# A change to a kernel

A Trainium2 kernel in raw Bass. Each change is traced through the code before it is run; then its result is given, and at the end why.

## The inputs

From the reference program:

~~~python
kernel_name = 'mk_gnn_ffn_d1_gnn_r64_5c7ece'
~~~

The reference program's inputs, by name, type and shape:

~~~text
x: float32 [20000, 256]
src: int32 [10000]
dst: int32 [10000]
edge_attr_3: float32 [10000, 3]
edge_attr_8: float32 [10000, 8]
L0_gnn_fc_w1: float32 [8, 64]
L0_gnn_fc_w2: float32 [64, 320]
L0_gnn_lin_w0: float32 [64, 64]
L0_gnn_lin_w1: float32 [64, 64]
L0_ffn_gate_w: float32 [256, 8]
L0_ffn_gate_b: float32 [8]
L0_ffn_w1: float32 [8, 256, 1024]
L0_ffn_b1: float32 [8, 1024]
L0_ffn_w2: float32 [8, 1024, 256]
L0_ffn_b2: float32 [8, 256]
~~~

## The kernel

This version passes the check below. Parts that the changes do not touch are left out, as marked.

~~~python
from contextlib import ExitStack
import numpy as np
import concourse.bass as bass
from concourse import mybir
ALU = mybir.AluOpType
ACT = mybir.ActivationFunctionType
AX = mybir.AxisListType
F32 = mybir.dt.float32
F32R = mybir.dt.float32r
BF16 = mybir.dt.bfloat16
I32 = mybir.dt.int32
U32 = mybir.dt.uint32
P = 128
D = 256
MUL = 64
NN, NE = 20000, 10000
GT = 4
GR = GT * P
NG = -(-NN // GR)
NT = NG * GT
ROWS = NG * GR
EG = -(-NE // GR)
# ... lines 23 to 33 stand in the diff
        grown = {}
        for blocks, tokens in least_tokens.items():
            for own in range(LEAST_TILES, ET + 1):
                needed = tokens + (P * (own - 1) + 1 if own > LEAST_TILES else 0)
                total = blocks + own // BT + 1
                if needed <= NN:
                    grown[total] = min(needed, grown.get(total, NN))
        least_tokens = grown
    return max(least_tokens)
NB = most_blocks()
NST = NB * BT
CODE = 47 * P
EPS = 1e-5
LARGEST = float(np.finfo(np.float32).max)
class Chain:
    def __init__(self, engine, sem, spare=None):
        self.engine, self.sem, self.base, self.n, self.spare = engine, sem, 0, 0, spare
    def apart(self):
        self.engine.sem_inc(self.spare, 1)
    def mark(self, ins):
        ins.then_inc(self.sem, 1)
        self.n += 1
        return ins
    def wait(self, back=0):
        self.engine.wait_ge(self.sem, self.base + (self.n - back))
    def link(self, ins):
        self.mark(ins)
        self.wait()
        if self.spare is not None:
            self.apart()
    def enter(self, base):
        self.base, self.n = base, 0
class Constants:
    def __init__(self, ctx, nc, io):
        self.io = io
        self.tiles = {}
        for name, shape in (
            ("ident", [P, P]),
            ("gate_w", [P, 2, NEXP]),
            ("gate_b", [P, NEXP]),
            ("valid", [P, NT]),
            ("code", [P, NT]),
            ("falling", [P, NEXP]),
            ("thresholds", [P, ET]),
            ("before", [P, P]),
            ("iota", [P, 256]),
            ("ones_row", [P, NT]),
            ("write_counts", [1, EG]),
            ("b1", [P, NEXP, HID // P]),
        ):
            self.tiles[name] = ctx.enter_context(nc.sbuf_tensor(f"c_{name}", shape, F32))
        self.loaded = ctx.enter_context(nc.semaphore("constants_loaded"))
    def load(self, sp):
        for name, tile in self.tiles.items():
            sp.dma_start(tile[:], self.io[name]).then_inc(self.loaded, 16)
    def wait(self, engine):
        engine.wait_ge(self.loaded, 16 * len(self.tiles))
    def __getitem__(self, name):
        return self.tiles[name]
def edge_and_node_block(nc, io, x1, shared, rows_in, constants):
# ... lines 94 to 104 left out
    with ExitStack() as ctx:
        def sb(name, shape, dt=F32):
            return ctx.enter_context(nc.sbuf_tensor(name, shape, dt))
        def ps(name, shape, dt=F32):
            return ctx.enter_context(nc.psum_tensor(name, shape, dt))
        def sem(name):
            return ctx.enter_context(nc.semaphore(name))
# ... lines 112 to 236 left out
        def _(sp):
# ... lines 238 to 297 left out
            constants.wait(sp)
# ... lines 299 to 392 left out
        def _(act):
            def rows_by_direction(g, tiles):
                for t in tiles:
# ... lines 396 to 398 left out
                if GT - 1 in tiles:
# ... lines 400 to 527 left out
        def _(v):
            chain = Chain(v, dve_step)
            tt, ts = nc.vector.tensor_tensor, nc.vector.tensor_scalar
# ... lines 531 to 545 left out
            def own_node_rstd(n):
                m = CT * len(BATCHES[n])
                stt = nc.vector.scalar_tensor_tensor
                v.wait_ge(node_mv_ready, BATCHES[n][-1] + 1)
                chain.link(ts(own_var[:, :m], node_mv[n % 2][:, :m, 1], EPS, None, ALU.add))
                chain.link(ts(own_bits[:, :m], own_var[:, :m].bitcast(I32), 1, None, ALU.logical_shift_right))
                chain.link(ts(own_root[:, :m].bitcast(I32), own_bits[:, :m], -1.0, float(MAGIC), ALU.mult, ALU.add))
                for i in range(3):
                    chain.link(stt(out=own_t[:, :m], in0=own_root[:, :m], scalar=-0.5, in1=own_var[:, :m], op0=ALU.mult,
                                   op1=ALU.mult))
                    chain.link(tt(own_u[:, :m], own_t[:, :m], own_root[:, :m], ALU.mult))
                    if i < 2:
                        chain.link(stt(out=own_root[:, :m], in0=own_u[:, :m], scalar=1.5, in1=own_root[:, :m],
# ... lines 559 to 562 left out
            def node_coefs(n):
# ... lines 564 to 567 left out
                ts(node_scale[n % 4][:, :m], node_rstd[n % 2][:, :m], 1.0, None, ALU.add)
# ... lines 569 to 593 left out
            def receivers(g):
# ... lines 595 to 598 left out
                for t in range(GT):
                    ins = nc.vector.scalar_tensor_tensor(
                        out=same[h][t][:], in0=dst_row[h][:, t * P:],
                        scalar=dst_f[:, GT * g + t:GT * g + t + 1], in1=upper[:, :GR - t * P],
                        op0=ALU.is_equal, op1=ALU.mult, accum_out=later[:, t:t + 1])
                ins.then_inc(same_ready, 1)
                v.wait_ge(same_ready, g + 1)
                chain.link(nc.vector.scalar_tensor_tensor(
                    out=pick[:], in0=later[:], scalar=1.0, in1=dst_less_trash[:, GT * g:GT * (g + 1)],
                    op0=ALU.is_equal, op1=ALU.mult))
                tt(upd_row[:, GT * g:GT * (g + 1)], pick[:], trash[:, GT * g:GT * (g + 1)], ALU.add).then_inc(row_ready, 1)
            def messages(g, between=None):
# ... lines 611 to 621 left out
                chain.mark(tt(tmp_d[:], xv[:, :, 1, :, 0], xv[:, :, 2, :, 1], ALU.add))
                chain.mark(tt(tmp_e[:], xs[:, :, 0], w(0), ALU.mult))
                chain.mark(tt(vec(tmp_b), xv[:, :, 0], w3(2), ALU.mult))
                chain.mark(tt(vec(tmp_c), xs[:, :, 1:4].rearrange("p t j u -> p t u j"), w3(1), ALU.mult))
                chain.wait(3)
                chain.mark(tt(tmp_f[:], tmp_d[:], xv[:, :, 3, :, 2], ALU.add))
                for i in range(3):
                    a, b = (i + 1) % 3, (i + 2) % 3
                    chain.mark(tt(vec(tmp_a)[:, :, :, i], xv[:, :, b + 1, :, a], xv[:, :, a + 1, :, b],
# ... lines 631 to 633 left out
                chain.wait(3)
                chain.mark(tt(tmp_d[:], tmp_f[:], w(3), ALU.mult))
                chain.wait(1)
                tt(vec(tmp_h), vec(tmp_a), w3(4), ALU.mult).then_inc(w_taken, 1)
                chain.mark(tt(tmp_g[:], tmp_b[:], tmp_c[:], ALU.add))
                chain.wait(1)
                chain.mark(tt(msg[h][:, :, :, 0], tmp_e[:], tmp_d[:], ALU.add))
                v.wait_ge(w_taken, g + 1)
                chain.wait(1)
                tt(msg[h][:, :, :, 1:], vec(tmp_g), vec(tmp_h), ALU.add).then_inc(msg_ready, 1)
            def step(g):
                receivers(g)
                if g + 2 < STEPS:
                    messages(g, 2 * g + 4)
                    node_coefs(BATCH[2 * g + 2])
                    node_statistics(2 * g + 5)
                else:
                    if g + 2 == STEPS:
                        node_coefs(BATCH[NC - 1])
                    messages(g)
                for n in range(EG):
                    if statistics_step(n) == g:
                        edge_statistics(n)
                for n in range(EG):
                    if coefs_step(n) == g:
                        edge_coefs(n)
# ... lines 660 to 665 left out
            def overlapping_writes():
                constants.wait(v)
# ... lines 668 to 672 left out
            def directions():
                stt = nc.vector.scalar_tensor_tensor
                chain.link(ts(root_bits[:], edge_len[:].bitcast(I32), 1, None, ALU.logical_shift_right))
                chain.link(ts(root[:].bitcast(I32), root_bits[:], -1.0, float(MAGIC), ALU.mult, ALU.add))
                for _ in range(4):
                    chain.link(stt(out=root_t[:], in0=root[:], scalar=-0.5, in1=edge_len[:], op0=ALU.mult, op1=ALU.mult))
                    chain.link(tt(root_u[:], root_t[:], root[:], ALU.mult))
                    chain.link(stt(out=root[:], in0=root_u[:], scalar=1.5, in1=root[:], op0=ALU.add, op1=ALU.mult))
                chain.link(tt(root_t[:], edge_len[:], root[:], ALU.mult))
                chain.link(ts(root_u[:], root_t[:], 1e-9, None, ALU.add))
# ... lines 683 to 688 left out
            chain.link(ts(edge_vec[:], edge_vec[:], 3 ** 0.5, None, ALU.mult))
            directions()
            v.wait_ge(tables_in, 96)
            for n, f in enumerate((2 ** -0.5, 3 ** -0.5, 3 ** -0.5, 6 ** -0.5, 6 ** -0.5)):
                ins = ts(fc2[:, n * MUL:(n + 1) * MUL], fc2[:, n * MUL:(n + 1) * MUL], f / 8, None, ALU.mult)
# ... lines 694 to 698 left out
            chain.link(ts(last_chunk[:], last_row[:], (CT * P).bit_length() - 1, None, ALU.logical_shift_right))
            ts(chunks_col[:], last_chunk[:], 1.0, float(NC), ALU.add, ALU.min).then_inc(chunks_ready, 1)
# ... lines 701 to 703 left out
            ts(lin[:], lin[:], 1 / (16 * 8), None, ALU.mult).then_inc(lin_scaled, 1)
# ... lines 705 to 713 left out
            for g in range(EG):
                step(g)
                if g == 1:
                    overlapping_writes()
def routing_block(nc, io, x1, shared, rows_in, idx_row, put_row, first_block, first_wide, weights, constants):
# ... lines 719 to 726 left out
    with ExitStack() as ctx:
        def sb(name, shape, dt=F32):
            return ctx.enter_context(nc.sbuf_tensor(name, shape, dt))
        def ps(name, shape, dt=F32):
            return ctx.enter_context(nc.psum_tensor(name, shape, dt))
        def sem(name):
            return ctx.enter_context(nc.semaphore(name))
        stats = sb("stats", [P, NT, 6])
        half_gap = sb("half_gap", [P, CC])
        square = sb("square", [P, CC])
        spread = sb("spread", [P, CC])
        inverse = sb("inverse", [P, CC])
        centre = sb("centre", [P, NT])
        stat = sb("stat", [P, NT, 4])
        power = sb("power", [P, CC])
        power_sum = sb("power_sum", [P, NT])
        put_trash = sb("put_trash", [P, BT + NST])
        row_bits = sb("row_bits", [P, NST + 2 * BT], I32)
        tile_bits = sb("tile_bits", [P, NST + 2 * BT], I32)
        ident = constants["ident"]
        gate_w = constants["gate_w"]
        gate_b = constants["gate_b"]
        mean_of = sb("mean_of", [P, P])
        centred = sb("centred", [P, 2, NEXP])
        gate_parts = sb("r_gate_parts", [P, 2, 2, NEXP], F32R)
        raw_logits = sb("raw_logits", [P, NT, 2 * NEXP])
        logits = sb("logits", [P, NT, NEXP])
        below = sb("below", [P, NT, NEXP])
        valid = constants["valid"]
        code = constants["code"]
        falling = constants["falling"]
        thresholds = constants["thresholds"]
        before_f = constants["before"]
        before = sb("before", [P, P], BF16)
        ones = sb("ones", [P, P], BF16)
        ones_row = constants["ones_row"]
        iota = constants["iota"]
        iota_q = sb("iota_q", [P, NST, Q], BF16)
        code_b = sb("code_b", [P, NT], BF16)
        falling_b = sb("falling_b", [P, NEXP], BF16)
        best = sb("best", [P, NT])
        is_best = sb("is_best", [P, NT, NEXP], BF16)
        score = sb("score", [P, NT, NEXP], BF16)
        first = sb("first", [P, NT], BF16)
        chosen = sb("chosen", [P, NT, NEXP], BF16)
        upto = sb("upto", [P, NEXP, NT])
        place = sb("place", [P, NT, NEXP])
        packed = sb("packed", [P, NT])
        packed_i = sb("packed_i", [P, NT], I32)
        rank_i = sb("rank_i", [P, NT], I32)
        high_i = sb("high_i", [P, NT], I32)
        low_i = sb("low_i", [P, NT], I32)
        upto_end = sb("upto_end", [P, NEXP])
        more = sb("more", [P, NEXP, ET])
# ... lines 781 to 788 stand in the diff
        narrow = sb("narrow", [P, NEXP])
        begin_narrow = sb("begin_narrow", [P, NEXP])
        begin_high = sb("begin_high", [P, NEXP])
        begin_tile = sb("begin_tile", [P, NT])
# ... lines 793 to 799 stand in the diff
        slot_tile = sb("slot_tile", [P, NT], BF16)
        slot_row = sb("slot_row", [P, NT], BF16)
        slot_code = sb("slot_code", [P, NST], I32)
        empty = sb("empty", [P, NST])
        rows = shared[:].rearrange("p (g t d) -> p g t d", t=GT, d=D)
        with ExitStack() as of_load:
            def load_sb(name, shape, dt=F32):
                return of_load.enter_context(nc.sbuf_tensor(name, shape, dt))
            xt_hi = [load_sb(f"xt_hi{h}", [P, 2, GR], F32R) for h in range(2)]
            xt_lo = [load_sb(f"xt_lo{h}", [P, 2, GR], F32R) for h in range(2)]
            lt = [load_sb(f"lt{h}", [2 * NEXP, GR]) for h in range(2)]
        quarters = shared[:].bitcast(BF16).rearrange("p (n b r q) -> p n b r q", n=4, r=P, q=Q)
        in_row = [quarters[:, h] for h in range(2)]
        in_code = [quarters[:, 2 + h] for h in range(2)]
        in_tile = [sb(f"in_tile{h}", [P, V // Q, NST, Q], BF16) for h in range(2)]
        banks = ps("banks", [P, 8, 512])
        ps_t = [banks[:, 2 * h:2 * h + 2] for h in range(2)]
        ps_l = [banks[:, 4 + h] for h in range(2)]
        ps_lt = [banks[:2 * NEXP, 6 + h] for h in range(2)]
        ps_mean = banks[:, 7]
        ps_place = banks[:, 0:3].rearrange("p b c -> p (b c)")
        ps_total = banks[:, 3:6].rearrange("p b c -> p (b c)")
        ps_code = banks[:, 6]
        step_dve = sem("step_dve")
        step_pool = sem("step_pool")
        mean_ready = sem("mean_ready")
        mean_summed = sem("mean_summed")
        stats_ready = sem("stats_ready")
        coef_ready = sem("r_coef_ready")
        shift_ready = sem("shift_ready")
        in_code_act = sem("in_code_act")
        zeroed = sem("zeroed")
        below_ready = sem("below_ready")
        power_ready = sem("power_ready")
        prob_kept = sem("prob_kept")
        stat_out = sem("stat_out")
        trash_in = sem("trash_in")
        turned = sem("turned")
        gate_ready = sem("r_gate_ready")
        lt_ready = sem("lt_ready")
        lt_taken = sem("lt_taken")
        xt_act = sem("xt_act")
        xt_dve = sem("xt_dve")
        logits_ready = sem("logits_ready")
        logits_taken = sem("logits_taken")
        scaled_ready = sem("scaled_ready")
        chosen_ready = sem("chosen_ready")
        counted = sem("counted")
        ones_ready = sem("ones_ready")
        slots_ready = sem("slots_ready")
        in_row_ready = sem("in_row_ready")
# ... lines 851 to 873 left out
        def _(pool):
            chain = Chain(pool, step_pool)
            tt, ts = nc.gpsimd.tensor_tensor, nc.gpsimd.tensor_scalar
            def coefs(n):
                t = slice(CC * n, CC * (n + 1))
                pool.wait_ge(stats_ready, CG * (n + 1))
                chain.mark(tt(half_gap[:], stats[:, t, 1], stats[:, t, 4], ALU.subtract))
                chain.mark(tt(spread[:], stats[:, t, 2], stats[:, t, 5], ALU.add))
                chain.wait(1)
                chain.mark(tt(square[:], half_gap[:], half_gap[:], ALU.mult))
                chain.wait(1)
                chain.mark(ts(spread[:], spread[:], 4 / D, 4 * EPS, ALU.mult, ALU.add))
                chain.wait()
                chain.link(tt(spread[:], spread[:], square[:], ALU.add))
                chain.link(tt(inverse[:], spread[:], power[:], ALU.pow))
                ts(stat[:, t, 0], inverse[:], 2.0, None, ALU.mult).then_inc(coef_ready, 1)
                pool.wait_ge(coef_ready, n + 1)
            def shifts():
                chain.link(tt(centre[:], stats[:, :, 1], stats[:, :, 4], ALU.add))
                chain.link(tt(centre[:], centre[:], stat[:, :, 0], ALU.mult))
                ts(stat[:, :, 1], centre[:], -0.5, None, ALU.mult).then_inc(shift_ready, 1)
# ... lines 895 to 1019 left out
        def _(v):
            chain = Chain(v, step_dve)
            tt, ts, stt, red = (nc.vector.tensor_tensor, nc.vector.tensor_scalar,
                                nc.vector.scalar_tensor_tensor, nc.vector.tensor_reduce)
            def statistics(g):
                v.wait_ge(rows_in[g % U], 16 * (g // U + 1))
                for t in range(GT):
                    ins = nc.vector.bn_stats(stats[:, GT * g + t], rows[:, g % U, t])
                ins.then_inc(stats_ready, 1)
            def turned_half(g):
                v.wait_ge(xt_act, g + 1)
                if g >= 2:
                    v.wait_ge(lt_ready, g - 1)
                tt(xt_lo[g % 2][:], ps_t[g % 2], xt_hi[g % 2][:].bitcast(F32), ALU.subtract).then_inc(xt_dve, 1)
            nc.vector.memset(mean_of[:], 1 / D).then_inc(mean_ready, 1)
            nc.vector.tensor_copy(before[:], before_f[:])
            nc.vector.tensor_copy(iota_q[:], iota[:, :NST].unsqueeze(2).broadcast_to([P, NST, Q]))
            nc.vector.tensor_copy(code_b[:], code[:])
            nc.vector.tensor_copy(falling_b[:], falling[:])
            nc.vector.memset(stat[:, :, 3], 0.0).then_inc(zeroed, 1)
            v.wait_ge(mean_summed, 1)
            chain.link(tt(centred[:], gate_w[:], ps_mean[:, :NEXP].unsqueeze(1).broadcast_to([P, 2, NEXP]),
                          ALU.subtract))
            chain.link(nc.vector.tensor_copy(gate_parts[:, :, 0], centred[:]))
            tt(gate_parts[:, :, 1], centred[:], gate_parts[:, :, 0].bitcast(F32), ALU.subtract).then_inc(gate_ready, 1)
            statistics(0)
            for g in range(NG):
                if g + 1 < NG:
                    statistics(g + 1)
                turned_half(g)
            def over_experts(x):
                return x.unsqueeze(2).broadcast_to([P, NT, NEXP])
            def over_tokens(x):
                return x[:].unsqueeze(1).broadcast_to([P, NT, NEXP])
            v.wait_ge(scaled_ready, NCO)
            chain.link(red(best[:], logits[:], AX.X, ALU.max))
            chain.link(tt(is_best[:], logits[:], over_experts(best[:]), ALU.is_equal))
            chain.link(tt(score[:], is_best[:], over_tokens(falling_b), ALU.mult))
            chain.link(red(first[:], score[:], AX.X, ALU.max))
            chain.mark(tt(chosen[:], score[:], over_experts(first[:]), ALU.is_equal))
            chain.wait()
            tt(chosen[:, NN // P:], chosen[:, NN // P:],
               valid[:, NN // P:].unsqueeze(2).broadcast_to([P, NT - NN // P, NEXP]),
               ALU.mult).then_inc(chosen_ready, 1)
            tt(below[:], logits[:], over_experts(best[:]), ALU.subtract).then_inc(below_ready, 1)
            totals = ps_total[:, :NEXP * NT].rearrange("p (t e) -> p t e", e=NEXP)
            passed = ps_place[:, :NEXP * NT].rearrange("p (t e) -> p t e", e=NEXP)
            v.wait_ge(counted, 1)
            for e in range(NEXP):
                ins = nc.vector.tensor_tensor_scan(upto[:, e], ones_row[:], totals[:, :, e], 0.0, ALU.mult, ALU.add)
            chain.link(ins)
            chain.link(nc.vector.tensor_copy(upto_end[:], upto[:, :, NT - 1]))
            chain.link(tt(more[:], upto_end[:].unsqueeze(2).broadcast_to([P, NEXP, ET]),
# ... lines 1073 to 1088 stand in the diff
            chain.mark(tt(first_wide[:], begin[:1], narrow[:1], ALU.add))
            v.wait_ge(counted, 2)
            chain.wait(3)
            for e in range(NEXP):
                ins = stt(out=place[:, :, e], in0=upto[:, e], scalar=begin_high[:, e:e + 1], in1=passed[:, :, e],
                          op0=ALU.add, op1=ALU.add)
            chain.link(ins)
            chain.link(tt(place[:], place[:], chosen[:], ALU.mult))
            chain.link(red(packed[:], place[:], AX.X, ALU.add))
            chain.link(nc.vector.tensor_copy(packed_i[:], packed[:]))
            chain.mark(ts(rank_i[:], packed_i[:], RANKS - 1, None, ALU.bitwise_and))
            chain.mark(ts(low_i[:], packed_i[:], P - 1, None, ALU.bitwise_and))
            chain.mark(ts(own_packed[:], packed_i[:], 15, None, ALU.logical_shift_right))
# ... lines 1102 to 1115 stand in the diff
            def by_slot(x, k, n):
                return (x[:, V * k:V * (k + 1)].rearrange("p (b q) -> p b q", q=Q)
                        .unsqueeze(2).broadcast_to([P, V // Q, n, Q]))
            def places(n):
                return iota_q[:, :n].unsqueeze(1).broadcast_to([P, V // Q, n, Q])
            for k in range(KT):
                h = k % 2
                if k >= 2:
                    v.wait_ge(table_step, k - 1)
                tt(in_row[h], places(P), by_slot(slot_row, k, P), ALU.is_equal).then_inc(in_row_ready, 1)
                tt(in_tile[h][:], places(NST), by_slot(slot_tile, k, NST), ALU.is_equal).then_inc(in_tile_ready, 1)
                v.wait_ge(in_row_ready, k + 1)
                half = slice(0, V // Q // 2)
                tt(in_code[h][:, half], in_row[h][:, half], by_slot(code_b, k, P)[:, half],
                   ALU.mult).then_inc(in_code_ready, 1)
                if k == 1:
                    v.wait_ge(power_ready, 1)
                    chain.link(red(power_sum[:], logits[:], AX.X, ALU.add))
                    nc.vector.reciprocal(stat[:, :, 2], power_sum[:]).then_inc(prob_kept, 1)
            v.wait_ge(table_step, KT)
            chain.link(ts(slot_code[:], ps_code[:, :NST].bitcast(I32), 16, None, ALU.logical_shift_right))
            chain.mark(ts(empty[:], slot_code[:], 0.0, float(ROWS - 1 + CODE), ALU.is_equal, ALU.mult))
            chain.mark(nc.vector.memset(idx_row[:], ROWS - 1))
            v.wait_ge(trash_in, 16)
            chain.mark(ts(put_row[:, :BT], put_trash[:, :BT], -float(CODE), None, ALU.add))
            chain.wait()
            chain.link(stt(out=idx_row[:, :NST, 0], in0=slot_code[:], scalar=-float(CODE), in1=empty[:], op0=ALU.add,
                           op1=ALU.add))
            chain.link(stt(out=empty[:], in0=slot_code[:], scalar=0.0, in1=put_trash[:, BT:], op0=ALU.is_equal,
                           op1=ALU.mult))
            chain.mark(stt(out=put_row[:, BT:], in0=slot_code[:], scalar=-float(CODE), in1=empty[:], op0=ALU.add,
                           op1=ALU.add))
            chain.mark(ts(row_bits[:], idx_row[:, :, 0], P - 1, None, ALU.bitwise_and))
            chain.link(ts(tile_bits[:], idx_row[:, :, 0], 7, None, ALU.logical_shift_right))
            chain.link(stt(out=idx_row[:, :, 1], in0=row_bits[:], scalar=float(NT), in1=tile_bits[:], op0=ALU.mult,
                           op1=ALU.add))
class Weights:
    W1 = 2 * HID
    COLS = W1 + HID // P * D
    CUT = 512
    CUTS = COLS // CUT
    def __init__(self, ctx, nc, io):
        def sb(name, dt):
            return ctx.enter_context(nc.sbuf_tensor(name, [P, self.COLS], dt))
        self.raw = sb("w_raw", F32)
        self.hi = [sb(f"w_hi{s}", F32R) for s in range(2)]
        self.lo = [sb(f"w_lo{s}", F32R) for s in range(2)]
        self.raw_in = [ctx.enter_context(nc.semaphore(f"raw_in{n}")) for n in range(2)]
        self.hi_ready = ctx.enter_context(nc.semaphore("hi_ready"))
        self.lo_ready = ctx.enter_context(nc.semaphore("lo_ready"))
        self.hi_own = ctx.enter_context(nc.semaphore("hi_own"))
# ... lines 1167 to 1197 left out
def expert_block(nc, io, out, idx_row, put_row, first_block, first_wide, weights, constants):
    KF = HID // P
    KJ = KF // 2
# ... lines 1201 to 1204 left out
    with ExitStack() as ctx:
        def sb(name, shape, dt=F32):
            return ctx.enter_context(nc.sbuf_tensor(name, shape, dt))
        def ps(name, shape, dt=F32):
            return ctx.enter_context(nc.psum_tensor(name, shape, dt))
        def sem(name):
            return ctx.enter_context(nc.semaphore(name))
# ... lines 1212 to 1222 left out
        h_hi = sb("h_hi", [P, KF, BR], F32R)
        h_lo = sb("h_lo", [P, KF, BR], F32R)
# ... lines 1225 to 1257 left out
        def bounds(engine, e):
            return (engine.value_load(first_block[0:1, bass.ds(e, 1)], min_val=0, max_val=NB - LEAST),
                    engine.value_load(first_wide[0:1, bass.ds(e, 1)], min_val=1, max_val=NB - LEAST + 1),
                    engine.value_load(first_block[0:1, bass.ds(e + 1, 1)], min_val=LEAST, max_val=NB))
        def last_bound(engine):
            return engine.value_load(first_block[0:1, NEXP:NEXP + 1], min_val=LEAST * NEXP, max_val=NB)
# ... lines 1264 to 1273 left out
        def _(pool):
# ... lines 1275 to 1303 left out
            blocks = last_bound(pool)
            with pool.Fori(0, blocks) as b:
# ... lines 1306 to 1310 left out
            add_rows(blocks - 1)
            pool.wait_ge(written, 16 * BT * blocks + (16 * BT + 16))
            pool.wait_ge(gathered, 32 * BT * blocks + 64 * BT)
        @block.scalar
        def _(act):
            def indices(b):
                nc.scalar.copy(idx_now[:], idx_row[:, bass.ds(BT * b, BT), :]).then_inc(idx_ready, 1)
            def normalise(b):
                act.wait_ge(gathered, 32 * BT * b + 32 * BT)
                act.sem_inc(spare_act, 1)
                indices(b + 1)
                for i in range(BT):
                    ins = nc.scalar.activation(xn[:, i], xg[:, i], ACT.Identity,
                                               bias=sg[:, i, 1:2], scale=sg[:, i, 0:1])
                ins.then_inc(xn_ready, 1)
            def keep_prob():
                nc.scalar.copy(prob_next[:], sg[:, :, 2]).then_inc(prob_next_ready, 1)
            def take_high(b):
                act.wait_ge(turned, b + 1)
                nc.scalar.copy(x_hi[:], ps_x[:, :, :BR]).then_inc(x_hi_ready, 1)
            def relu(e, b, f, n):
                act.wait_ge(h_ready, KF * b + (f + 1))
                act.wait_ge(h_lo_ready, KJ * b + (f // 2 + 1))
                act.sem_inc(spare_act, 1)
                nc.scalar.activation(h_hi[:, f, :n * P], ps_h[:, f % SLOTS, :n * P], ACT.Relu, bias=b1[:, e, f:f + 1])
                nc.scalar.activation(h_all[f // 2 % 2][:, f % 2, :n * P], ps_h[:, f % SLOTS, :n * P], ACT.Relu,
                                     bias=b1[:, e, f:f + 1]).then_inc(h_taken, 1)
            def scale_rows(b):
                act.wait_ge(y_sum_ready, b + 2)
                act.wait_ge(prob_ready, b + 2)
                act.wait_ge(parts_ready, 3 * b + 6)
                act.wait_ge(clean_ready, b + 2)
                act.sem_inc(spare_act, 1)
                for i in range(BT):
                    ins = nc.scalar.activation(y_all[:, i], y_sum[:, i], ACT.Copy, scale=prob[:, i:i + 1])
                ins.then_inc(y_all_ready, 1)
            act.sem_inc(h_taken, SLOTS)
            act.wait_ge(cleared, 1)
            normalise(0)
            keep_prob()
            take_high(0)
            def step(e, b, n, split=None):
                for f in range(KF):
                    relu(e, b, f, n)
                    if f == 1:
                        scale_rows(b - 1)
                    if f == 3:
                        act.wait_ge(turned, b + 1)
                        act.sem_inc(spare_act, 1)
                        normalise(b + 1)
                        act.wait_ge(prob_ready, b + 2)
                        act.sem_inc(spare_act, 1)
                        keep_prob()
                    if split is not None and f >= KF - BY_ACT:
                        weights.split_high(nc, act, e + 1, split, f - (KF - BY_ACT))
                take_high(b + 1)
# ... lines 1367 to 1373 stand in the diff
            scale_rows(end - 1)
        @block.tensor
        def _(pe):
            def turn(b):
                pe.wait_ge(xn_ready, b + 1)
                for i in range(BT):
                    for c in range(2):
                        ins = nc.tensor.transpose(ps_x[:, c, i * P:(i + 1) * P], xn[:, i, c * P:(c + 1) * P],
                                                  ident[:])
                ins.then_inc(turned, 1)
            def up(b, s, f, tiles):
                pe.wait_ge(h_taken, KF * b + (f + 1))
                n = 0
                for c in range(2):
                    w = slice(c * HID + f * P, c * HID + (f + 1) * P)
                    for weights, x in ((w_hi, x_hi), (w_hi, x_lo), (w_lo, x_hi)):
                        ins = nc.tensor.matmul(ps_h[:, f % SLOTS, :tiles * P], weights[s][:, w], x[:, c, :tiles * P],
                                               start=n == 0, stop=n == 5)
                        n += 1
                ins.then_inc(h_ready, 1)
            def down(b, s, j, tiles):
                pe.wait_ge(h_taken, KF * b + (2 * j + 2 + SLOTS))
                pe.wait_ge(h_lo_ready, KJ * b + (j + 3))
                for i in range(tiles):
                    for f in (2 * j, 2 * j + 1):
# ... lines 1399 to 1406 stand in the diff
                pe.wait_ge(lo_ready, CUTS * e + CUTS)
                pe.wait_ge(x_hi_ready, b + 1)
                pe.wait_ge(x_lo_ready, b + 1)
                for f in range(KF):
                    up(b, e % 2, f, tiles)
                pe.wait_ge(y_sum_ready, b + 1)
                for j in range(KJ):
                    ins = down(b, e % 2, j, tiles)
                    if j == 0:
                        turn(b + 1)
                ins.then_inc(y_ready, 1)
            turn(0)
# ... lines 1419 to 1425 stand in the diff
        def _(v):
            tt, ts = nc.vector.tensor_tensor, nc.vector.tensor_scalar
            def take_low(b):
                v.wait_ge(x_hi_ready, b + 1)
                tt(x_lo[:], ps_x[:, :, :BR], x_hi[:].bitcast(F32), ALU.subtract).then_inc(x_lo_ready, 1)
            def split_hidden(b, j, n):
                pair = slice(2 * j, 2 * j + 2)
                v.wait_ge(h_taken, KF * b + (2 * j + 2 + SLOTS))
                tt(h_lo[:, pair, :n * P], h_all[j % 2][:, :, :n * P], h_hi[:, pair, :n * P].bitcast(F32),
                   ALU.subtract).then_inc(h_lo_ready, 1)
            def next_prob(b):
                v.wait_ge(prob_next_ready, b + 1)
                v.wait_ge(y_all_ready, b + 1)
                v.sem_inc(spare_dve, 1)
                nc.vector.tensor_copy(prob[:], prob_next[:]).then_inc(prob_ready, 1)
            def find_infinite(b):
                v.wait_ge(y_all_ready, b + 2)
                v.wait_ge(clean_ready, b + 2)
                v.sem_inc(spare_dve, 1)
                ts(positive[:], y_all[:], LARGEST, 1e4, ALU.is_gt, ALU.mult).then_inc(parts_ready, 1)
                ts(negative[:], y_all[:], -LARGEST, -1e4, ALU.is_lt, ALU.mult).then_inc(parts_ready, 1)
                ts(finite[:], y_all[:], 0.0, 0.0, ALU.mult, ALU.is_equal).then_inc(parts_ready, 1)
            def add_infinities(b):
                v.wait_ge(parts_ready, 3 * b + 9)
                v.wait_ge(written, 16 * BT * b + (16 * BT + 16))
                v.sem_inc(spare_dve, 1)
                nc.vector.tensor_copy(put_now[:], put_row[:, bass.ds(BT * b + BT, BT)])
                tt(clean[:], positive[:], negative[:], ALU.add).then_inc(infinite_ready, 1)
            def keep_finite(b):
                v.wait_ge(infinite_ready, b + 2)
                v.sem_inc(spare_dve, 1)
                nc.vector.copy_predicated(clean[:], finite[:], y_all[:]).then_inc(clean_ready, 1)
            nc.vector.memset(prob[:], 0.0).then_inc(prob_ready, 1)
            v.sem_inc(y_sum_ready, 1)
            v.sem_inc(h_lo_ready, 2)
            v.sem_inc(parts_ready, 3)
            v.sem_inc(clean_ready, 1)
            for n in range(CUTS):
                weights.split_low(v, tt, 0, 0, n, n + 1)
            take_low(0)
            def step(e, b, n, split=None):
                for j in range(KJ):
                    split_hidden(b, j, n)
                    if j == 0:
                        next_prob(b)
                        find_infinite(b - 1)
                    if split is not None:
                        for c in (2 * j, 2 * j + 1):
                            if c < CUTS - BY_ACT:
                                weights.split_own(nc, v, tt, e + 1, split, BY_ACT + c, (CUTS - BY_ACT) * e + c + 1)
                            else:
                                a = c - (CUTS - BY_ACT)
                                weights.split_low(v, tt, e + 1, split, a, CUTS + BY_ACT * e + a + 1)
                take_low(b + 1)
                add_infinities(b - 1)
                keep_finite(b - 1)
                v.wait_ge(y_ready, b + 1)
                tt(y_sum[:, :n], ps_y[:, :n], b2[:, bass.ds(e, 1)].broadcast_to([P, n, D]),
                   ALU.add).then_inc(y_sum_ready, 1)
# ... lines 1485 to 1491 stand in the diff
            blocks = last_bound(v)
            find_infinite(blocks - 1)
            add_infinities(blocks - 1)
            keep_finite(blocks - 1)
def build(nc, io, out):
    with ExitStack() as ctx:
        def table(name, shape):
            return ctx.enter_context(nc.sbuf_tensor(name, shape, I32))
        constants = Constants(ctx, nc, io)
        shared = ctx.enter_context(nc.sbuf_tensor("shared", [P, 4 * GT * D], F32))
        rows_in = [ctx.enter_context(nc.semaphore(f"rows_in{g}")) for g in range(4)]
        edge_and_node_block(nc, io, out, shared, rows_in, constants)
        idx_row = table("idx_row", [P, NST + 2 * BT, 2])
        put_row = table("put_row", [P, BT + NST])
        first_block = table("first_block", [1, NEXP + 1])
        first_wide = table("first_wide", [1, NEXP])
        weights = Weights(ctx, nc, io)
        routing_block(nc, io, out, shared, rows_in, idx_row, put_row, first_block, first_wide, weights, constants)
        expert_block(nc, io, out, idx_row, put_row, first_block, first_wide, weights, constants)
def layout(x, src, dst, ea3, ea8, w):
    f = np.float32
    pad = EPAD - NE
    own = np.arange(GR)
    xp = np.concatenate([x, np.zeros((ROWS - NN, D), f)])
    srcp = np.concatenate([src, np.zeros(pad, np.int32)]).astype(np.int32)
    dstp = np.concatenate([dst, (ROWS + np.arange(NE, EPAD) % (2 * GR))]).astype(np.int32)
    ea3p = np.concatenate([ea3, np.zeros((pad, 3), f)])
    ea8p = np.concatenate([ea8, np.zeros((pad, 8), f)])
    lin = np.zeros((MUL, 2, 2, 2, MUL), f)
    for c in range(2):
        for a in range(2):
            lin[:, a, c, a] = w["L0_gnn_lin_w1"] if c or a else w["L0_gnn_lin_w0"]
    t = np.arange(NT)
    p = np.arange(P)[:, None]
    return {
        "gate_w": w["L0_ffn_gate_w"].reshape(2, P, NEXP).transpose(1, 0, 2),
        "gate_b": np.broadcast_to(w["L0_ffn_gate_b"], (P, NEXP)),
        "w1": w["L0_ffn_w1"],
        "w2": w["L0_ffn_w2"],
        "b1": w["L0_ffn_b1"].reshape(NEXP, HID // P, P).transpose(2, 0, 1),
        "b2": w["L0_ffn_b2"].reshape(1, NEXP * D),
        "ident": np.eye(P, dtype=f),
        "valid": (t * P + p < NN).astype(f),
        "code": ((1 + p / P) * 2.0 ** (t - 80)).astype(f),
        "falling": np.broadcast_to(NEXP - np.arange(NEXP), (P, NEXP)).astype(f),
        "thresholds": np.broadcast_to(P * np.arange(ET), (P, ET)).astype(f),
        "put_trash": ROWS + CODE + (np.arange(BT + NST) % BT * P + p).astype(f),
        "before": -(np.arange(P) <= p).astype(f),
        "iota": np.broadcast_to(np.arange(256), (P, 256)).astype(f),
        "ones_row": np.ones((P, NT), f),
        "write_counts": (64 * ((np.arange(EG) + 1) // 2)).reshape(1, EG).astype(f),
# ... lines 1543 to 1572 left out
~~~

## The check

Each version is built for the chip and then run in the instruction-level simulator with its race detector on. The run must end, and the outputs must be finite and agree with the reference within bounds. A version can fail by a data race, a semaphore race, a deadlock, NaN or inf, wrong values, a read of memory that it has not written, or a refusal by the build. The simulator fills memory that was never written with NaN and refuses most reads of bytes that still belong to an earlier tile.

## Change 1, to the kernel above

~~~diff
--- before.py
+++ after.py
@@ -23,11 +23,11 @@
 EPAD = EG * GR
 NEXP, HID = 8, 1024
 CAP = -(-5 * NN // (4 * NEXP))
-BT = 3
+BT = 4
 BR = BT * P
 ET = -(-CAP // P)
-LEAST = 3
-LEAST_TILES = 8
+LEAST = 4
+LEAST_TILES = 14
 def most_blocks():
     least_tokens = {0: 0}
     for _ in range(NEXP):
@@ -781,8 +781,8 @@
         tiles_sum = sb("tiles_sum", [P, NEXP])
         tiles_least = sb("tiles_least", [P, NEXP])
         tiles = sb("tiles", [P, NEXP])
-        tiles_43 = sb("tiles_43", [P, NEXP], I32)
-        tiles_third = sb("tiles_third", [P, NEXP], I32)
+        tiles_i = sb("tiles_i", [P, NEXP], I32)
+        tiles_fourth = sb("tiles_fourth", [P, NEXP], I32)
         blocks = sb("blocks", [P, NEXP])
         last_block = sb("last_block", [P, NEXP])
         begin = sb("begin", [P, NEXP])
@@ -793,7 +793,8 @@
         own_packed = sb("own_packed", [P, NT], I32)
         own_block = sb("own_block", [P, NT], I32)
         own_narrow = sb("own_narrow", [P, NT], I32)
-        half_i = sb("half_i", [P, NT], I32)
+        high_43 = sb("high_43", [P, NT], I32)
+        third_i = sb("third_i", [P, NT], I32)
         skipped = sb("skipped", [P, NT])
         kept = sb("kept", [P, NT])
         shifted = sb("shifted", [P, NT])
@@ -1073,16 +1074,16 @@
                           thresholds[:].unsqueeze(1).broadcast_to([P, NEXP, ET]), ALU.is_gt))
             chain.link(red(tiles_sum[:], more[:], AX.X, ALU.add))
             chain.link(ts(tiles_least[:], tiles_sum[:], float(LEAST_TILES), None, ALU.max))
-            chain.link(stt(out=tiles[:], in0=tiles_least[:], scalar=9.0, in1=tiles_least[:], op0=ALU.is_equal,
+            chain.link(stt(out=tiles[:], in0=tiles_least[:], scalar=16.0, in1=tiles_least[:], op0=ALU.is_equal,
                            op1=ALU.add))
-            chain.link(ts(tiles_43[:], tiles[:], 43.0, None, ALU.mult))
-            chain.link(ts(tiles_third[:], tiles_43[:], 7, None, ALU.logical_shift_right))
-            chain.link(ts(blocks[:], tiles_third[:], 1.0, None, ALU.add))
+            chain.link(nc.vector.tensor_copy(tiles_i[:], tiles[:]))
+            chain.link(ts(tiles_fourth[:], tiles_i[:], 2, None, ALU.logical_shift_right))
+            chain.link(ts(blocks[:], tiles_fourth[:], 1.0, None, ALU.add))
             chain.mark(stt(out=narrow[:], in0=blocks[:], scalar=float(BT), in1=tiles[:], op0=ALU.mult, op1=ALU.subtract))
             chain.link(nc.vector.tensor_tensor_scan(last_block[:], ones_row[:, :NEXP], blocks[:], 0.0,
                                                     ALU.mult, ALU.add))
             chain.link(tt(begin[:], last_block[:], blocks[:], ALU.subtract))
-            chain.link(stt(out=begin_narrow[:], in0=begin[:], scalar=4.0, in1=narrow[:], op0=ALU.mult, op1=ALU.add))
+            chain.link(stt(out=begin_narrow[:], in0=begin[:], scalar=8.0, in1=narrow[:], op0=ALU.mult, op1=ALU.add))
             chain.mark(ts(begin_high[:], begin_narrow[:], float(RANKS), None, ALU.mult))
             chain.mark(nc.vector.tensor_copy(first_block[:, 1:], last_block[:1]))
             chain.mark(nc.vector.memset(first_block[:, :1], 0))
@@ -1102,14 +1103,15 @@
             chain.wait(2)
             chain.mark(stt(out=kept[:], in0=rank_i[:], scalar=float(CAP), in1=valid[:], op0=ALU.is_lt, op1=ALU.mult))
             chain.mark(ts(high_i[:], rank_i[:], 7, None, ALU.logical_shift_right))
-            chain.mark(ts(half_i[:], rank_i[:], 8, None, ALU.logical_shift_right))
-            chain.wait(3)
-            chain.mark(ts(own_narrow[:], own_packed[:], 3, None, ALU.bitwise_and))
-            chain.mark(ts(own_block[:], own_packed[:], 2, None, ALU.logical_shift_right))
-            chain.wait(4)
+            chain.wait(2)
+            chain.mark(ts(own_narrow[:], own_packed[:], 7, None, ALU.bitwise_and))
+            chain.mark(ts(own_block[:], own_packed[:], 3, None, ALU.logical_shift_right))
+            chain.wait(2)
+            chain.link(ts(high_43[:], high_i[:], 43.0, None, ALU.mult))
+            chain.link(ts(third_i[:], high_43[:], 7, None, ALU.logical_shift_right))
             chain.link(stt(out=shifted[:], in0=kept[:], scalar=-1000.0, in1=low_i[:], op0=ALU.mult, op1=ALU.add))
             chain.mark(ts(slot_row[:], shifted[:], 1000.0, None, ALU.add))
-            chain.link(tt(skipped[:], half_i[:], own_narrow[:], ALU.min))
+            chain.link(tt(skipped[:], third_i[:], own_narrow[:], ALU.min))
             chain.link(stt(out=begin_tile[:], in0=own_block[:], scalar=float(BT), in1=high_i[:], op0=ALU.mult, op1=ALU.add))
             tt(slot_tile[:], begin_tile[:], skipped[:], ALU.add).then_inc(slots_ready, 1)
             v.wait_ge(slots_ready, 1)
@@ -1367,7 +1369,7 @@
             for e in range(NEXP):
                 start, wide, end = bounds(act, e)
                 with act.Fori(start, wide) as b:
-                    step(e, b, 2)
+                    step(e, b, BT - 1)
                 step(e, wide, BT, 1 - e % 2 if e + 1 < NEXP else None)
                 with act.Fori(wide + 1, end) as b:
                     step(e, b, BT)
@@ -1399,8 +1401,8 @@
                         w = slice(W1 + f * D, W1 + (f + 1) * D)
                         for n, (x, weights) in enumerate(((h_hi, w_hi), (h_hi, w_lo), (h_lo, w_hi))):
                             ins = nc.tensor.matmul(ps_y[:, i], x[:, f, i * P:(i + 1) * P], weights[s][:, w],
-                                                   start=i != 1 and f == 0 and n == 0,
-                                                   stop=f == KF - 1 and n == 2 and i > 0)
+                                                   start=i % 2 == 0 and f == 0 and n == 0,
+                                                   stop=f == KF - 1 and n == 2 and (i % 2 == 1 or i == tiles - 1))
                 return ins
             def step(e, b, tiles):
                 pe.wait_ge(hi_ready, CUTS + BY_ACT * e)
@@ -1419,7 +1421,7 @@
             for e in range(NEXP):
                 start, wide, end = bounds(pe, e)
                 with pe.Fori(start, wide) as b:
-                    step(e, b, 2)
+                    step(e, b, BT - 1)
                 with pe.Fori(wide, end) as b:
                     step(e, b, BT)
         @block.vector
@@ -1485,7 +1487,7 @@
             for e in range(NEXP):
                 start, wide, end = bounds(v, e)
                 with v.Fori(start, wide) as b:
-                    step(e, b, 2)
+                    step(e, b, BT - 1)
                 step(e, wide, BT, 1 - e % 2 if e + 1 < NEXP else None)
                 with v.Fori(wide + 1, end) as b:
                     step(e, b, BT)
~~~

### Trace

1. Hunks in diff order.
   - BT 3→4, LEAST 4, LEAST_TILES 14. This changes BR, NB, NST and every buffer sized by them.
   - Tables renamed to `tiles_i` and `tiles_fourth`.
   - `half_i` is replaced by `high_43` and `third_i`, all [P, NT] I32.
   - Block arithmetic divides by 4 instead of 3, and the packing factor goes from 4 to 8.
   - Slot arithmetic uses a 3-bit narrow field and a division by 3, with new chain waits.
   - Act, PE and DVE narrow steps use BT - 1 = 3 tiles.
   - `ps_y` start and stop flags now go by bank pair.

2. Sizes. CAP = 3125 and ET = 25. An expert has 4 blocks at its minimum (14//4+1), so the base is 32. One extra block starts at 16 tiles (1921 tokens), two at 20 (2433), three at 24 (2945). Six experts at 24 tiles take 17670 tokens and leave 2330, enough for one at 16. Twenty extra blocks would need 17670+2433 = 20103 > 20000. The alternative 5×2945+2×2433 = 19591 also gives 19. So NB = 51 and NST = 204. `iota` has 256 columns, so `iota[:, :NST]` fits. A slot tile index of at most 203 is exact in bf16. `ps_code[:, :NST]` needs 204 of 512 columns.

3. Do blocks and narrow agree with capacity? `blocks` = tiles>>2, plus 1, and `narrow` = 4·blocks − tiles.
   - 14 gives 4 and 2; 15 gives 4 and 1; 16 is raised to 17, giving 5 and 3.
   - 19 gives 5 and 1; 20 gives 6 and 4; 24 gives 7 and 4; 25 gives 7 and 3.
   
   Capacity is 3·narrow + 4·(blocks−narrow) = tiles in each case. Narrow runs from 1 to 4 and stays below blocks, so `step(e, wide, BT, ...)` is always inside the expert and `Fori(wide + 1, end)` never starts past its end.

4. Packing. `begin_narrow` = 8·begin + narrow. The later shift by 15 goes with `RANKS - 1` as the mask, so RANKS = 32768. With begin at most 47, 8·47+4 = 380, and 380·32768 = 12451840. Adding a rank below 20000 stays under 2^24, so fp32 is exact. Unpacking `& 7` and `>> 3` matches the factor 8, and narrow 4 needs the third bit, which is there.

5. Division by 3: `high_43` = 43·high, then >> 7. For 2: 86>>7 = 0; for 3: 129>>7 = 1; for 23: 989>>7 = 7; for 24: 1032>>7 = 8. The excess 43/128 − 1/3 is 0.0026 per unit, harmless below 128, and kept ranks have high at most 24. Slot tile = 4·block + high + min(high//3, narrow). With narrow 2: high 5 gives 5+1 = 6, high 6 gives 6+2 = 8, high 13 gives 15. That is one-to-one and skips tiles 3 and 7, exactly the tiles that a narrow step omits. Dropped tokens keep `slot_row` at 1000 or more and match no row.

6. Chain waits, counting from N after `packed_i`. Marks: rank N+1, low N+2, own_packed N+3. The wait(2) covers N+1 for `kept` and `high_i` (N+4, N+5). The next wait(2) covers N+3, so `own_packed` is complete before `own_narrow` and `own_block` (N+6, N+7). The third wait(2) covers N+5, so `high_i` is complete before `high_43`. That link waits for everything, then `third_i` links too. `shifted` reads `kept` and `low_i`, both complete. `slot_row` is marked and the link of `skipped` waits past it. `tiles_i` is written by `tensor_copy` under a link before the shift. All new integer tables are written under their new names before being read, and the shifts take I32 in and out.

7. Are the PSUM flags right? Each `ps_y` tile is 256 fp32, so two tiles share a bank if the array is contiguous from a bank start; its declaration is left out. The old `i != 1` has the same shape. The Trainium skill's PSUM page says `first_mm` clears the bits of the whole 2 KiB bank, and a matmul without it overwrites where the bit is clear. Now i=0 starts bank A and i=1 overwrites then accumulates; i=2 starts bank B and i=3 joins. Tile i=2's f=0 n=0 matmul precedes any of i=3, and i=2 clears nothing in bank A. In a narrow step i=2 is `tiles - 1` and stops its bank. For j above 0 no start occurs, so sums survive.

8. Widths. `up` streams 4·128 = 512 columns, exactly one bank. `turn` writes four 128-column transposes per half, also 512. With two banks for `ps_x` and 1024 fp32 of `ps_y` (two banks), four slots of `ps_h` would fill eight. SLOTS is not printed, but `ps_x[:, :, :BR]` is a slice, which suggests bank-wide storage already.

9. The overlay of `in_tile`. `of_load` closes before `in_tile` is allocated, so the pair can lie over `xt_*`. From `quarters`, V = 8192/4/128 = 16; a pair grows from 12288 to 13056 bytes, and may now touch `xt_lo[1]`. Could PE still be reading it? DVE writes `in_tile` only after `v.wait_ge(scaled_ready, NCO)`, and the scaled logits come after the last transposed block's matmuls. The omitted engines carry the middle links, but the same chain must already cover `xt_hi[1]`, read by the same group's matmuls.

10. The expert space sum. Weights 80 KiB, shared 16, constants about 4.5, h_hi and h_lo 32, h_all 8, x_hi and x_lo 8, xg and xn 8, y_sum and y_all 8, four infinity-handling buffers at most 16, b2 8, index tables about 2.5. That is near 191 KiB against about 208 usable. Some buffers are unseen, so the total is an estimate. Routing: raw_logits 10, logits, below, upto and place 20, in_tile 13, the remaining tables well under 40, over 100 persistent; it also fits.

11. Does the fourth tile meet unwritten bytes? Block 0 is narrow, so `y_sum[:, 3]` is not computed there, yet `scale_rows(0)` reads it. `scale_rows(-1)` in the first step already reads `y_sum[:, i]` for every i in range(BT) before any y is computed, so whatever precedes `cleared` must fill the full buffer; the exact line is left out. Relu writes, `split_hidden` reads and `down` reads all stop at three tiles in a narrow step.

12. Are the register bounds still true? `wide` has max_val NB − LEAST + 1 = 48. A last expert with 14 tiles starting at 47 would have wide 49, over the stated bound. That needs the extreme load of step 2. With about 2500 tokens per expert (20 tiles, 6 blocks), totals sit near 48 and the last wide lies near 46. The bound is loose in principle only. First blocks start at 0 and the last bound is at least 32, as stated.

13. Weight slots and trash rows. Expert e+1's split goes into the slot of e−1 during block `wide`; narrow is at least 1, so a block of e always comes before. `put_trash` names rows ROWS to ROWS+511, inside the 1024 spare rows that `dstp` already uses. DMA counts are expressed through BT; the pool body is partly left out.

14. Weighing. No printed line yields a certain fault. The riskiest new access is the fourth tile of `ps_y` joining bank B without a start, closed by `start=i % 2 == 0 and f == 0 and n == 0`. Residual risks are unseen SBUF or PSUM declarations and the loose `wide` bound. The forecast is a pass.

Verdict before the run: it passes the check (chance of passing: 80 in 100).

### Result

The version passed the check. It also gave the right result on a Trainium2 chip.

## Why change 1 passed

A near version failed with a data race:

~~~text
RaceCondition: Single-core race (core 0)
READ(high_43) without proper synchronization with prior op WRITE(high_43) which is DVE instruction #1244, but this READ is only synchronized with DVE instructions through #1243.
Prior Instruction I-6863 : DVE TensorScalarPtr wait:S[step_dve]>=33 out=[dt.int32@high_43_set:[[160, 128], [1, 160]]] in=[dt.int32@high_i_set:[[160, 128], [1, 160]], 43] op0=AluOpType.mult reverse0=False op1=AluOpType.bypass reverse1=False apply_transpose=False is_tensor_scalar_addr=False is_scalar_tensor_tensor=False is_tensor_tensor_scan=False negate_second_output=False  update:S[step_dve]++1
[cut]
~~~

From that version to this one:

~~~diff
--- before.py
+++ after.py
@@ -1108,6 +1108,5 @@
             chain.mark(ts(own_block[:], own_packed[:], 3, None, ALU.logical_shift_right))
             chain.wait(2)
-            chain.mark(ts(high_43[:], high_i[:], 43.0, None, ALU.mult))
-            chain.wait(1)
+            chain.link(ts(high_43[:], high_i[:], 43.0, None, ALU.mult))
             chain.link(ts(third_i[:], high_43[:], 7, None, ALU.logical_shift_right))
             chain.link(stt(out=shifted[:], in0=kept[:], scalar=-1000.0, in1=low_i[:], op0=ALU.mult, op1=ALU.add))
~~~

The easiest place to break is the new division by three. `third_i` reads `high_43`, which the DVE instruction just before it writes. `Chain.wait(back)` waits for `self.base + (self.n - back)`, so only back 0 covers the last marked instruction, and `link` uses back 0.

Let N be the count after `packed_i`. Then `own_block` is N+7 and `high_43` is N+8. In this version `chain.link(ts(high_43[:], high_i[:], 43.0, None, ALU.mult))` waits for N+8 before the shift starts.

The near version marked `high_43` and then called `chain.wait(1)`, which waits only for N+7. Its message fits: the write of `high_43` is DVE #1244, and the read is synchronized only through #1243. The reading instruction is cut off; it is likely the shift into `third_i`.

The rule is in the message, and the Trainium skill's VectorE page agrees: the DRAIN does not make a same-engine read-after-write safe. The near version on a chip was not run.

The other waits also hold. Before `kept` and `high_i` the wait covers N+1, before `own_narrow` and `own_block` N+3, and before `high_43` N+5, which is `high_i`. The next link also completes `third_i` before `skipped` reads it.

The trace in hindsight. The forecast was right, and step 6 decided it: "That link waits for everything". Step 14 ranked the fourth `ps_y` tile as the riskiest access, while the near version broke at the pair in step 6.

Recounted: NB 51 and NST 204; an `in_tile` pair of 13056 bytes; 43·24 = 1032, shifted to 8; an expert space estimate near 191 KiB.

The result settles for this input the doubts of steps 7, 8, 9, 10 and 11, which rested partly on left-out declarations, links or initialisation. Step 12 stays open: with 51 blocks in all, the last `wide` can be 49 against the stated 48. The passing version has that loose bound; such a load was not run.

To carry over. When a change inserts a new intermediate between two DVE instructions, count the marks and check that the wait before its reader covers the writer itself; `wait(1)` straight after the write leaves it out.
